# A change to a kernel

A Trainium2 kernel in raw Bass. Each change is traced through the code before it is run; then its result is given, and at the end why.

## The inputs

The reference program's inputs, by name, type and shape:

~~~text
L0_attn_x: float32 [8, 1024, 256]
L0_attn_W_in: float32 [768, 256]
L0_attn_W_out: float32 [256, 256]
L0_ffn_routing_W: float32 [8, 256]
L0_ffn_expert_bias: float32 [8]
L0_ffn_sW1: float32 [256, 128]
L0_ffn_sb1: float32 [128]
L0_ffn_sW2: float32 [128, 256]
L0_ffn_sb2: float32 [256]
L0_ffn_rW1: float32 [8, 256, 128]
L0_ffn_rb1: float32 [8, 128]
L0_ffn_rW2: float32 [8, 128, 256]
L0_ffn_rb2: float32 [8, 256]
L0_c: float32 [8, 256]
L0_wmod: float32 [256, 1536]
~~~

## The kernel

This version passes the check below. Parts that the changes do not touch are left out, as marked.

~~~python
import concourse.bass as bass
from concourse import mybir
from contextlib import ExitStack
import math
import numpy as np
B, S, D = 8, 1024, 256
P = 128
KD = D // P
H, DH = 16, 16
E = 8
NE = E + 1
K = 2
LOG1P = (2.0000000076817583, 0.666663216413768, 0.40024595230747134, 0.2796515774481493, 0.2815777836368378)
HID = 4 * D // E
CT = 512
NT = CT // P
CB = S // CT
# ... lines 18 to 22 left out
QS = 32
SPL = 2 * (3 * E + 1)
LQ = 2 * QS
NB = P // H
NW = 6
TB = CT // NB
# ... lines 29 to 46 left out
def constants():
    c = {k: np.zeros((P, n), np.float32) for k, n in CONSTS.items()}
    c["ident"] = np.eye(P, dtype=np.float32)
    ch = np.arange(P)
    for o in range(4):
        c["headsum"][ch, o * QS + o * HPH + ch // DH] = 1.0
    for (n, half), (g, r) in ROWS.items():
# ... lines 54 to 65 left out
def build(nc, x_d, w_in_d, w_out_d, rout_d, ebias_d, sw1_d, sb1_d, sw2_d, sb2_d,
# ... lines 67 to 73 left out
    with ctx:
        def sb(name, shape, dt=f32):
            return ctx.enter_context(nc.sbuf_tensor(name, shape, dt))
        def sem(name):
            return ctx.enter_context(nc.semaphore(name))
        const = sb("const", [P, sum(CONSTS.values())])
        cv, at = {}, 0
# ... lines 81 to 83 left out
        ident = cv["ident"]
        tie = cv["tie"].unsqueeze(1).to_broadcast([P, NT, E * E])
        PC = ("-half", "half", "one", "eps", "1/D", "e")
# ... lines 87 to 89 left out
        w1H = sb("w1H", [P, NE, KD, HID], f32r)
        w1L = sb("w1L", [P, NE, KD, HID], f32r)
        w2 = sb("w2", [P, NE, D])
        wo = sb("wo", [P, KD, D])
        wo_g = sb("wo_g", [P, KD, D])
        rt = sb("rt", [P, KD, 2, QS], f32r)
        r2 = sb("r2", [SPL, D], f32r)
        mods = sb("mods", [P, 4, KD, B])
        gates = sb("gates", [P, 2, D])
        gate_rows = nc.dram_tensor("gate_rows", [B, 2 * D], f32).ap()
        cf_rows = nc.dram_tensor("cf_rows", [E, CT], f32).ap()
        inv_rows = nc.dram_tensor("inv_rows", [H, CT], f32).ap()
        bqkv = sb("bqkv", [P, 6, B])
# ... lines 103 to 109 left out
        ms = sb("ms", [P, 2, 12, NT])
# ... lines 111 to 114 left out
        NF = 18
        feat = sb("feat", [P, NF, KD, CT])
        K0, K1, Q0, Q1, V0, KS, KT3, KA, KT5, QSQ, QT3, QA, QT5, W = range(14)
# ... lines 118 to 131 left out
        rest = sb("rest", [P, NT, E])
        split = sb("split", [P, NT, P // 2])
        cf = split[:, :, SPL:SPL + E]
        cfR = sb("cfR", [SPL, CT], f32r)
        cfT = sb("cfT", [P // 2, CT])
        cfw = sb("cfw", [P, NW, CT])
        NG = 3
# ... lines 139 to 159 stand in the diff
            at_late[0] += n
            return v
        w1f = [tmp_late(KD * HID).rearrange("p (k h) -> p k h", k=KD)] \
            + [x1[:, e // (E // 2), e % (E // 2)].rearrange("p (k h) -> p k h", k=KD) for e in range(E)]
        w1f_routed = x1.rearrange("p s t (k h) -> p (s t) k h", k=KD)
        b1_rows, b1T, eb = tmp_late(HID), tmp_late(NE), tmp_late(1)
        rtF = tmp_late(KD * QS).rearrange("p (k e) -> p k e", k=KD)
        r2f, r2h, r2l = tmp_late(D), tmp_late(D), tmp_late(D)
        assert at_late[0] <= NG * CT and NT * D == KD * HID * (E // 2)
        tr = [ctx.enter_context(nc.psum_tensor(f"tr{k}", [P, CT], f32)) for k in range(2)]
        ring = [ctx.enter_context(nc.psum_tensor(f"ring{k}", [P, CT], f32)) for k in range(2)]
        cfb = ctx.enter_context(nc.psum_tensor("cfb", [P, CT], f32))
        misc = ctx.enter_context(nc.psum_tensor("misc", [P, CT], f32))
        acc = [ctx.enter_context(nc.psum_tensor(f"acc{k}", [P, 2, D], f32)) for k in range(2)]
        x_loaded = [sem(f"x_loaded{p}") for p in range(CB)]
        x1_stored = [sem(f"x1_stored{p}") for p in range(CB)]
        stored = [sem(f"stored{p}") for p in range(CB)]
# ... lines 177 to 214 left out
        NLOG, NSOFT, NCF, NSPLIT, NMV = 7, 10, 3, 7, 11
        late_products, late_biases, late_weights = (sem(f"late_{n}") for n in ("bias_products", "biases", "weights"))
# ... lines 217 to 228 left out
        def number(i, p):
            return CB * i + p
# ... lines 231 to 242 left out
        HALVES = ["k0", "k1", "q0", "q1", "v0", "v1"]
        CHUNK0 = {u: (k, k % 2) for k, u in enumerate(HALVES)}
# ... lines 245 to 247 left out
        def xin_of(i, p):
            if isinstance(i, int):
                return xin[:, CB * (i % 2) + p]
            return xin[:, bass.ds(CB * (i % 2) + p, 1)].rearrange("p a t d -> p (a t) d")
        def col(t, i):
            return t[:, i:i + 1] if isinstance(i, int) else t[:, bass.ds(i, 1)]
        def gate(which):
            return gates[:, which:which + 1].to_broadcast([P, 2, D])
        def f(n):
            return feat[:, n]
        def k_(what, n):
            at = PC.index(what)
            return pool_c[:, at:at + 1].to_broadcast([P, n])
        def inv_std(pool, n, i, p):
            c = number(i, p)
            pool.wait_ge(stats_ready[n], c + 1)
            ge(pool, norm_ready[n], c)
            m0, m1, s0, s1 = (stats[:, n, :, k] for k in (1, 4, 2, 5))
            t = lambda k: ms[:, n, k]
            nc.gpsimd.tensor_tensor(t(0), m0, m1, ALU.add).then_inc(mv_steps[n], 1)
            nc.gpsimd.tensor_tensor(t(1), m0, m1, ALU.subtract).then_inc(mv_steps[n], 1)
            nc.gpsimd.tensor_tensor(t(2), s0, s1, ALU.add).then_inc(mv_steps[n], 1)
            pool.wait_ge(mv_steps[n], NMV * c + 3)
            nc.gpsimd.tensor_tensor(t(3), t(0), k_("half", NT), ALU.mult).then_inc(mv_steps[n], 1)
            nc.gpsimd.tensor_tensor(t(4), t(1), k_("half", NT), ALU.mult).then_inc(mv_steps[n], 1)
            nc.gpsimd.tensor_tensor(t(5), t(2), k_("1/D", NT), ALU.mult).then_inc(mv_steps[n], 1)
            pool.wait_ge(mv_steps[n], NMV * c + 6)
            nc.gpsimd.tensor_tensor(t(6), t(4), t(4), ALU.mult).then_inc(mv_steps[n], 1)
            nc.gpsimd.tensor_tensor(t(7), t(5), k_("eps", NT), ALU.add).then_inc(mv_steps[n], 1)
            pool.wait_ge(mv_steps[n], NMV * c + 8)
            nc.gpsimd.tensor_tensor(t(8), t(6), t(7), ALU.add).then_inc(mv_steps[n], 1)
            pool.wait_ge(mv_steps[n], NMV * c + 9)
            nc.gpsimd.tensor_tensor(t(9), t(8), k_("-half", NT), ALU.pow) \
                .then_inc(mv_steps[n], 1)
            nc.gpsimd.tensor_tensor(t(10), t(0), k_("-half", NT), ALU.mult).then_inc(mv_steps[n], 1)
            pool.wait_ge(mv_steps[n], NMV * c + 11)
            nc.gpsimd.tensor_tensor(t(11), t(10), t(9), ALU.mult).then_inc(rstd_ready[n], 1)
        def token_stats(dve, n, i, p):
            c = number(i, p)
            ge(dve, rstd_ready[n], c)
            if n == 0:
                dve.wait_ge(x_loaded[p], 16 * (i + 1))
            src = xin_of(i, p) if n == 0 else x1[:, p]
            for t in range(NT):
                if n == 1:
                    dve.wait_ge(x1_ready, 2 * c + 1 + t // 2)
                last = nc.vector.bn_stats(stats[:, n, t], src[:, t])
            last.then_inc(stats_ready[n], 1)
# ... lines 296 to 302 left out
        def normalise_second(act, i, p):
# ... lines 304 to 306 left out
            for t in range(NT):
                last = nc.scalar.activation(ntok[:, t], x1[:, p, t], ACT.Identity, bias=ms[:, 1, 11, t:t + 1],
                                            scale=ms[:, 1, 9, t:t + 1])
            last.then_inc(norm_ready[1], 1)
# ... lines 311 to 343 stand in the diff
                    value = {"-half": -0.5, "half": 0.5, "one": 1.0, "eps": EPS_LN, "1/D": 1.0 / D, "e": math.e}[what]
                    nc.gpsimd.memset(pool_c[:, n:n + 1], value).then_inc(s_pow, 1)
                nc.gpsimd.memset(split[:, :, :], 1.0).then_inc(s_pow, 1)
                nc.gpsimd.memset(zero[:, :], 0.0).then_inc(s_pow, 1)
                nc.gpsimd.memset(logT[:, :], 0.0).then_inc(s_pow, 1)
# ... lines 349 to 368 stand in the diff
                    for k in range(KD):
                        last = nc.scalar.activation(winT[:, k, m * P:(m + 1) * P], ring[m % 2][:, k * P:(k + 1) * P],
                                                    ACT.Copy, scale=0.25 if m < 4 else 1.0)
# ... lines 372 to 429 stand in the diff
                        pe.wait_ge(s_winT, m - 1)
                    for k in range(KD):
# ... lines 432 to 466 stand in the diff
            def store_x1(i, p):
                sp.wait_ge(x1_ready, 2 * number(i, p) + 2)
                sp.dma_start(o_v[i, p], x1[:, p]).then_inc(x1_stored[p], 16)
            def load_gate(i, which):
                sp.dma_start(gates[:, which], gate_rows[i, which * D:(which + 1) * D].partition_broadcast(P)) \
                    .then_inc(gate_loaded[which], 16)
# ... lines 473 to 481 left out
            def spread_weights(i, p):
# ... lines 483 to 485 left out
                sp.dma_start(cf_rows, cfT[SPL:SPL + E, :]).then_inc(cf_written, 16)
                ge(sp, hidw_ready, E * c)
                sp.wait_ge(cf_written, 16 * (c + 1))
                for n, (a, b) in enumerate(((0, 1), (1, NW))):
                    sp.dma_start(cfw[:, a:b], cf_rows[a:b].partition_broadcast(P)).then_inc(cf_spread[n], 16)
            def spread_last_weights(i, p):
                c = number(i, p)
                sp.wait_ge(hidw_ready, E * c + E - NW)
                sp.dma_start(cfw[:, 0:E - NW], cf_rows[NW:E].partition_broadcast(P)).then_inc(cf_spread[2], 16)
            def step(i, p, gb, loads):
# ... lines 496 to 504 left out
                if number(i, p) and number(i, p) <= CB * B:
                    spread_weights(*later(i, p, -1))
                if loads or i < B:
                    store_x1(i, p)
                if loads:
                    load(sp, i + 2, p)
                if number(i, p) and number(i, p) <= CB * B:
# ... lines 512 to 517 stand in the diff
                step(1, p, True, True)
            for i in range(2, B - 2):
                for p in range(CB):
                    step(i, p, True, True)
            for i in (B - 2, B - 1, B):
                for p in range(CB):
# ... lines 524 to 528 left out
        def _(pool):
            g = nc.gpsimd
            def weigh_order_5(i, p):
# ... lines 532 to 534 left out
                g.tensor_tensor(f(W + 4), f(KT5), f(V0), ALU.mult).then_inc(weighted5, 1)
            def add_orders(i, p, n):
# ... lines 537 to 544 left out
                g.dma_start(f(into), f(of), accum_op=ALU.add).then_inc(added[n], 16)
# ... lines 546 to 556 left out
                g.tensor_tensor(b, best[:, PL].rearrange("p t k -> p (t k)"), k_("half", NT * K),
                                ALU.pow).then_inc(score_ready, 1)
            def split_weights(i, p):
# ... lines 560 to 567 left out
                def copy(out, in_):
# ... lines 569 to 575 left out
                copy(split[:, :, E:2 * E], part[:, 1])
                h = SPL // 2
                copy(split[:, :, h:h + 3 * E], split[:, :, 0:3 * E])
                assert n[0] == NSPLIT, n
            def add_to_output(i, p):
                pool.wait_ge(x1_stored[p], 16 * (i + 1))
                pool.wait_ge(ffn_gated, 2 * number(i, p) + 2)
# ... lines 583 to 599 stand in the diff
                if st["attn"]:
                    add_orders(i, p, 2)
                if st["norm"]:
                    inv_std(pool, 0, *later(i, p, 2))
                if st["second"]:
                    scores(*later(i, p, -1))
# ... lines 606 to 611 stand in the diff
                for p in range(CB):
                    step(i, p, ALL)
            for i, p, st in LAST:
                step(i, p, st)
        @block.scalar
        def _(act):
            a = nc.scalar
            def highs(n, i, p):
                c = number(i, p)
                for k in range(KD):
                    act.wait_ge(transposed[n], 2 * c + k + 1)
                    out = n1H[:, k] if n == 0 else n2H[:, p, k]
                    a.activation(out, tr[k][:, :], ACT.Copy,
                                 scale=col(mods[:, 2 * n + 1, k], i)).then_inc(high_ready[n], 1)
            def copy_qkv(i, p, use, half):
                at, bank = use[half]
                m = HALVES.index(half)
                act.wait_ge(ring_filled, at + 1)
                if m >= 4:
                    ge(act, weighted, (ND - 1) * number(i, p))
                    ge(act, weighted5, number(i, p))
                a.activation(feat[:, (K0 + p, Q0 + p, V0)[m // 2], m % 2], ring[bank][:, :], ACT.Identity,
                             bias=col(bqkv[:, (2, 3, 0, 1, 4, 5)[m]], i)).then_inc(ring_copied, 1)
            def square(i, p, q, which):
                c = number(i, p)
                x, s, qa, qb = ((K0 + p, KS, KA, KT5), (Q0 + p, QSQ, QA, QT5))[q]
                if which == 0:
                    act.wait_ge(clipped, 2 * c + q + 1)
                    ge(act, summed, 2 * c - 1 + q)
                    if q == 0:
                        ge(act, weighted, (ND - 1) * c)
                        ge(act, weighted5, c)
                    else:
                        ge(act, products, ND * c)
                    a.activation(f(s), f(x), ACT.Square).then_inc(squares, 1)
                else:
                    act.wait_ge(squares, 6 * c + 3 * q + 1)
                    a.activation(f((qa, qb)[which - 1]), f(s), ACT.Square,
                                 bias=cv["biases"][:, which - 1:which]).then_inc(squares, 1)
# ... lines 651 to 661 left out
            def hidden(i, p, use, e):
                at, bank = use[f"e{e}"]
# ... lines 664 to 668 left out
            def copy_logits(i, p):
# ... lines 670 to 672 left out
                a.activation(logT[0:LQ, :], misc[0:LQ, :], ACT.Identity, bias=col(blog, i)).then_inc(logT_ready, 1)
            def combine_rows(i, p):
# ... lines 675 to 677 left out
                a.activation(cfT[QS:SPL + E, :], misc[QS:SPL + E, :], ACT.Copy).then_inc(cf_ready, 1)
                a.activation(cfR[:, :], misc[0:SPL, :], ACT.Copy).then_inc(cf_ready, 1)
            def step(i, p, st):
                use = ring_of(i, p, st)
                nxt, prev, exp = later(i, p, 1), later(i, p, -1), later(i, p, -2)
                qkv, attn_, second, ffn = st["qkv"], st["attn"], st["second"], st["ffn"]
                def silu(e):
                    if ffn:
                        hidden(*exp, use, e)
                def copy(half):
# ... lines 688 to 706 left out
                silu(5)
                copy("v0")
                copy("v1")
                silu(6)
                if qkv:
# ... lines 712 to 720 stand in the diff
                if p == 1 and (not isinstance(i, int) or i < B):
# ... lines 722 to 734 stand in the diff
                step(i, p, st)
            with act.Fori(1, B - 1) as i:
                for p in range(CB):
                    step(i, p, ALL)
# ... lines 739 to 741 left out
        def _(dve):
            v = nc.vector
            def lows(n, i, p):
                c = number(i, p)
                for k in range(KD):
# ... lines 747 to 749 left out
                    v.scalar_tensor_tensor(out=out, in0=tr[k][:, :], scalar=col(mods[:, 2 * n + 1, k], i),
                                           in1=hi.bitcast(f32), op0=ALU.mult, op1=ALU.subtract).then_inc(low_ready[n], 1)
            def clip(i, p, use, q):
                dve.wait_ge(ring_copied, use[("k1", "q1")[q]][0] + 1)
                x = (K0, Q0)[q] + p
                v.tensor_scalar(f(x), f(x), CLIP, -CLIP, ALU.min, ALU.max).then_inc(clipped, 1)
            def odd(i, p, q):
# ... lines 757 to 761 left out
                v.scalar_tensor_tensor(out=f(t3), in0=f(s), scalar=-0.75, in1=f(x),
                                       op0=ALU.add, op1=ALU.mult).then_inc(odd_ready, 1)
                v.scalar_tensor_tensor(out=f(t5), in0=f(t5), scalar=-0.078125, in1=f(x),
                                       op0=ALU.add, op1=ALU.mult).then_inc(odd_ready, 1)
# ... lines 766 to 768 left out
            def weigh(i, p, j):
                c = number(i, p)
                n = BY_WEIGHT[j]
                val = f(V0)
                if j == 1:
                    ge(dve, projected, 2 * c)
                if j == 0:
                    v.tensor_tensor(f(W), f(K0 + p), val, ALU.mult).then_inc(weighted, 1)
                elif n == 1 or n == 3:
                    v.scalar_tensor_tensor(out=f(W + n), in0=f(KS if n == 1 else KA), scalar=-0.5 if n == 1 else -0.125,
                                           in1=val, op0=ALU.add, op1=ALU.mult).then_inc(weighted, 1)
                else:
                    dve.wait_ge(odd_ready, 4 * c + 1)
                    v.tensor_tensor(f(W + n), f(KT3), val, ALU.mult).then_inc(weighted, 1)
# ... lines 783 to 795 left out
            def carry_over(i, p, k):
                if p == 0:
                    at, n, j = ((0, 2, 1), (3, 2, 3), (2, 1, 4))[k]
# ... lines 799 to 855 left out
            def logit_parts(i, p):
                c = number(i, p)
                at = NLOG * c
# ... lines 859 to 880 left out
            def softplus(i, p):
                c = number(i, p)
                at = NSOFT * c
# ... lines 884 to 895 left out
                for k, m in enumerate((3, 2, 1)):
                    dve.wait_ge(soft_steps, at + 5 + k)
                    v.scalar_tensor_tensor(out=b(PL), in0=b(PL), scalar=LOG1P[m], in1=b(Z2),
                                           op0=ALU.add, op1=ALU.mult).then_inc(soft_steps, 1)
                dve.wait_ge(soft_steps, at + 8)
                v.scalar_tensor_tensor(out=b(PL), in0=b(PL), scalar=LOG1P[0], in1=b(Z),
                                       op0=ALU.add, op1=ALU.mult).then_inc(soft_steps, 1)
                dve.wait_ge(soft_steps, at + 9)
                v.tensor_tensor(b(PL), b(PL), b(MX), ALU.add).then_inc(soft_steps, 1)
            def combine_weights(i, p):
# ... lines 906 to 908 left out
                for k in range(K):
                    v.scalar_tensor_tensor(out=route[:, (C0, C1)[k]], in0=route[:, RANK], scalar=float(k),
                                           in1=best[:, AC, :, k:k + 1].to_broadcast([P, NT, E]),
                                           op0=ALU.is_equal, op1=ALU.mult).then_inc(cf_steps, 1)
                dve.wait_ge(cf_steps, NCF * c + 2)
                v.tensor_tensor(cf, route[:, C0], route[:, C1], ALU.add).then_inc(cf_steps, 1)
            def weigh_hidden(i, p, use, e):
                c = number(i, p)
                dve.wait_ge(ring_copied, use[f"e{e}"][0] + 1)
                dve.wait_ge(cf_spread[0 if e == 1 else 1 if e <= NW else 2], 16 * (c + 1))
                v.tensor_tensor(hid[:, e % NG], hid[:, e % NG], cfw[:, (e - 1) % NW], ALU.mult).then_inc(hidw_ready, 1)
            def output(i, p):
                c = number(i, p)
                dve.wait_ge(expert_done, NE * c + NE)
                dve.wait_ge(gate_loaded[1], 16 * (i + 1))
                ge(dve, stored[1 - p], 16 * (i + p))
                for h in range(2):
                    v.tensor_tensor(fin[:, 2 * h:2 * h + 2], acc[h][:, :, :], gate(1), ALU.mult).then_inc(ffn_gated, 1)
            def step(i, p, st):
                use = ring_of(i, p, st)
                nxt, prev, exp, after2 = later(i, p, 1), later(i, p, -1), later(i, p, -2), later(i, p, 2)
                norm, qkv, attn_, second, ffn = (st[k] for k in ("norm", "qkv", "attn", "second", "ffn"))
                def expert(e):
                    if ffn:
                        weigh_hidden(*exp, use, e)
                if second:
                    residual(*prev)
# ... lines 936 to 948 stand in the diff
                    prefix(i, p, 1)
                if attn_:
                    carry_over(i, p, 0)
                if second:
                    lows(1, *prev)
                if attn_:
# ... lines 955 to 973 left out
                if qkv:
                    clip(*nxt, use, 0)
                    clip(*nxt, use, 1)
                expert(5)
                if second:
                    softplus(*prev)
                if attn_:
                    invert(i, p)
# ... lines 982 to 1006 stand in the diff
                nc.vector.tensor_tensor(r2l[0:SPL, :], r2f[0:SPL, :], r2[:, :].bitcast(f32), ALU.subtract).then_inc(s_r2, 1)
                nc.vector.tensor_scalar(r2h[0:SPL, :], r2[:, :].bitcast(f32), cv["rowmask"][0:SPL, 0:1], None,
                                        ALU.mult).then_inc(s_r2, 1)
                dve.wait_ge(s_r2, 3)
                nc.vector.scalar_tensor_tensor(out=r2[:, :], in0=r2l[0:SPL, :], scalar=cv["rowmask"][0:SPL, 1:2],
                                               in1=r2h[0:SPL, :], op0=ALU.mult, op1=ALU.add).then_inc(s_r2, 1)
            def biases_out():
                dve.wait_ge(late_products, 1)
# ... lines 1015 to 1024 stand in the diff
                if number(i, p) == 0:
                    biases_out()
                    dve.wait_ge(late_biases, 2)
                    dve.wait_ge(late_weights, 2)
            for p in range(CB):
# ... lines 1030 to 1036 left out
        def _(pe):
            mm = nc.tensor.matmul
# ... lines 1039 to 1056 left out
            def project(i, p, use, half):
                c = number(i, p)
                pe.wait_ge(high_ready[0], 2 * c + 2)
                pe.wait_ge(low_ready[0], 2 * c + 2)
                at, bank = use[half]
                ge(pe, ring_copied, at - 1)
                w = (2, 3, 0, 1, 4, 5)[HALVES.index(half)]
                cols = slice(w * P, (w + 1) * P)
                split_product(ring[bank][:, :], [winH[:, k, cols] for k in range(KD)],
                              [winL[:, k, cols] for k in range(KD)], halves(n1H), halves(n1L)).then_inc(ring_filled, 1)
# ... lines 1067 to 1101 left out
            def denominators(i, p):
# ... lines 1103 to 1105 left out
                for b in range(2):
                    for t in range(NT):
                        at = t * P + b * TB
# ... lines 1109 to 1133 left out
            def expert_up(i, p, use, e):
                at, bank = use[f"e{e}"]
                pe.wait_ge(ring_copied, at - 1)
# ... lines 1137 to 1145 left out
            def expert_down(i, p, use, e):
                c = number(i, p)
                if e:
                    pe.wait_ge(hidw_ready, E * c + e)
# ... lines 1150 to 1155 left out
            def step(i, p, st):
                use = ring_of(i, p, st)
                nxt, prev, exp = later(i, p, 1), later(i, p, -1), later(i, p, -2)
                qkv, attn_, second, ffn = st["qkv"], st["attn"], st["second"], st["ffn"]
                def expert(e):
                    if ffn:
                        if e + 2 < NE:
                            expert_up(*exp, use, e + 2)
                        expert_down(*exp, use, e)
                if ffn:
# ... lines 1166 to 1175 stand in the diff
                        project(*nxt, use, half)
                expert(1)
                if second:
                    transposes(1, *prev, behind_norm=qkv)
                expert(2)
# ... lines 1181 to 1189 left out
                if qkv:
                    project(*nxt, use, "v0")
                    project(*nxt, use, "v1")
                expert(4)
                if attn_:
                    denominators(i, p)
                expert(5)
# ... lines 1197 to 1215 stand in the diff
            pe.wait_ge(late_weights, 2)
            pe.wait_ge(in_w2, 32)
            pe.wait_ge(s_r2, 4)
            for p in range(CB):
                step(1, p, ALL)
            with pe.Fori(2, B - 1) as i:
                for p in range(CB):
# ... lines 1223 to 1244 left out
~~~

## The check

Each version is built for the chip and then run in the instruction-level simulator with its race detector on. The run must end, and the outputs must be finite and agree with the reference within bounds. A version can fail by a data race, a semaphore race, a deadlock, NaN or inf, wrong values, a read of memory that it has not written, or a refusal by the build. The simulator fills memory that was never written with NaN and refuses most reads of bytes that still belong to an earlier tile. The race detector takes semaphore waits and drains, with what follows from them, as order. Queue order serves between TensorE's matmuls and transposes, except in the row-tile case below; on another engine it does not order a compute instruction's write after an earlier compute instruction's read, whatever the distance. It also counts as data races, when nothing orders them, two engines on one PSUM bank and 32-partition quadrant, reads included; two matmuls from different row tiles of one tiling mode into one bank and quadrant; and two Pool instructions in which different Q7 cores both read or both write the same 16 partitions, the cores being counted from each operand's start partition. A wait on an engine's compute instruction covers its earlier compute instructions. Most reads of SBUF or PSUM bytes last written under another tensor's name are refused, padding included.

## Change 1, to the kernel above

~~~diff
--- before.py
+++ after.py
@@ -139,21 +139,22 @@
         hid = sb("hid", [P, NG, CT])
         fin = sb("fin", [P, NT, D])
         flat = feat[:, :, :, :].rearrange("p n h t -> p (n h t)")
-        used = [0]
+        def slot(n, size):
+            return flat[:, n * KD * CT:n * KD * CT + size]
+        win_rows = slot(KS, 6 * D).rearrange("p (m d) -> p m d", m=6)
+        wmod_a = slot(KA, KD * 2 * D).rearrange("p (k n) -> p k n", k=KD)
+        c_rows, silu_c, rt_rows = (slot(KT5, 3 * D)[:, n * D:(n + 1) * D] for n in range(3))
+        winT = slot(W, KD * 3 * D).rearrange("p (k e) -> p k e", k=KD)
+        wmod_b = [slot(K1, 4 * D), slot(Q1, 4 * D)]
+        spare, used = cfw.rearrange("p e t -> p (e t)"), [0]
         def tmp(n):
-            v = flat[:, used[0]:used[0] + n]
+            v = spare[:, used[0]:used[0] + n]
             used[0] += n
             return v
-        win_rows = tmp(6 * D).rearrange("p (m d) -> p m d", m=6)
-        winT = tmp(KD * 3 * D).rearrange("p (k e) -> p k e", k=KD)
         wout_rows = tmp(2 * D).rearrange("p (m d) -> p m d", m=2)
-        wmod = tmp(KD * 6 * D).rearrange("p (k n) -> p k n", k=KD)
-        c_rows = tmp(D)
-        silu_c = tmp(D)
         scT = tmp(KD * B).rearrange("p (k b) -> p k b", k=KD)
-        rt_rows = tmp(D)
-        gsign, gneg, gabs, gfull = tmp(2 * D), tmp(2 * D), tmp(2 * D), tmp(2 * D)
-        assert used[0] <= NF * KD * CT
+        graw, gsign, gabs, gfull = tmp(2 * D), tmp(2 * D), tmp(2 * D), tmp(2 * D)
+        assert used[0] <= NW * CT
         late, at_late = hid.rearrange("p g t -> p (g t)"), [0]
         def tmp_late(n):
             v = late[:, at_late[0]:at_late[0] + n]
@@ -311,33 +312,37 @@
         def load(sp, i, p):
             ge(sp, x_loaded[p], 16 * i)
             sp.dma_start(xin_of(i, p), x_v[i, p]).then_inc(x_loaded[p], 16)
+        in_c, in_wmod_b = sem("in_c"), sem("in_wmod_b")
         in_win, in_wout, in_small, in_const, in_wmod, in_w1, in_w2, in_r2, in_gates = (
             sem(f"in_{n}") for n in ("win", "wout", "small", "const", "wmod", "w1", "w2", "r2", "gate_rows"))
         s_tr = sem("setup_transposed")
         s_silu, s_scT = sem("setup_silu"), sem("setup_scT")
         s_hi, s_mods, s_modps, s_gps, s_g1, s_g2 = (sem(f"setup_{n}") for n in (
             "high_parts", "mods", "mod_products", "gate_products", "gate_sign", "gate_abs"))
+        s_late_mods, s_bqkv, s_graw = sem("late_mod_products"), sem("setup_qkv_biases"), sem("gates_copied")
+        s_woutT, s_scaled = sem("w_out_transposed"), sem("late_mods")
         s_bias, s_b1T, s_r2 = sem("setup_bias_products"), sem("setup_b1T"), sem("setup_r2")
         s_winT, s_rtT, s_wo, s_pow = sem("setup_winT"), sem("setup_rtT"), sem("setup_wo"), sem("setup_exponents")
         with nc.Block() as block:
             @block.sync
             def _(sp):
-                sp.dma_start(c_rows[0:B, :], c_d).then_inc(in_small, 16)
-                sp.dma_start(rt_rows[0:E, :], rout_d).then_inc(in_small, 16)
-                sp.dma_start(b1_rows[0:1, :], sb1_d.rearrange("(a h) -> a h", a=1)).then_inc(in_small, 16)
-                sp.dma_start(b1_rows[1:NE, :], rb1_d).then_inc(in_small, 16)
-                sp.dma_start(eb[0:E, :], ebias_d.rearrange("(e a) -> e a", a=1)).then_inc(in_small, 16)
                 sp.dma_start(win_rows, w_in_d.rearrange("(m p) d -> p m d", p=P)).then_inc(in_win, 16)
                 for p in range(CB):
                     load(sp, 0, p)
-                sp.dma_start(wmod, wmod_d.rearrange("(k p) n -> p k n", p=P)).then_inc(in_wmod, 16)
-                sp.dma_start(wout_rows, w_out_d.rearrange("(m p) d -> p m d", p=P)).then_inc(in_wout, 16)
                 sp.dma_start(w1f[0], sw1_d.rearrange("(k p) h -> p k h", p=P)).then_inc(in_w1, 16)
                 sp.dma_start(w1f_routed.rearrange("p e k h -> p (e k) h"),
                              rw1_d.rearrange("e (k p) h -> p (e k) h", p=P)).then_inc(in_w1, 16)
-                sp.wait_ge(s_g2, 1)
-                sp.dma_start(gate_rows, gfull[0:B, :]).then_inc(in_gates, 16)
-                sp.wait_ge(in_gates, 16)
+                for k in range(KD):
+                    sp.dma_start(wmod_b[k], wmod_d[k * P:(k + 1) * P, 2 * D:6 * D]).then_inc(in_wmod_b, 16)
+                sp.dma_start(wout_rows, w_out_d.rearrange("(m p) d -> p m d", p=P)).then_inc(in_wout, 16)
+                sp.dma_start(w2[:, 0], sw2_d).then_inc(in_w2, 16)
+                sp.dma_start(w2[:, 1:NE], rw2_d.rearrange("e h d -> h e d")).then_inc(in_w2, 16)
+                for half in range(2):
+                    r = half * (SPL // 2)
+                    for copy in range(3):
+                        sp.dma_start(r2f[r + copy * E:r + (copy + 1) * E, :], rb2_d).then_inc(in_r2, 16)
+                    sp.dma_start(r2f[r + 3 * E:r + 3 * E + 1, :],
+                                 sb2_d.rearrange("(a d) -> a d", a=1)).then_inc(in_r2, 16)
             @block.gpsimd
             def _(pool):
                 for n, what in enumerate(PC):
@@ -349,20 +354,17 @@
                 nc.gpsimd.memset(rtF, 0.0).then_inc(s_pow, 1)
                 nc.gpsimd.memset(blog[:, :], 0.0).then_inc(s_pow, 1)
                 pool.wait_ge(s_pow, len(PC) + 5)
-                for p in range(CB):
-                    inv_std(pool, 0, 0, p)
+                inv_std(pool, 0, 0, 0)
             @block.scalar
             def _(act):
+                act.dma_start(c_rows[0:B, :], c_d).then_inc(in_c, 16)
                 act.dma_start(const[:, :], const_d).then_inc(in_const, 16)
-                act.dma_start(w2[:, 0], sw2_d).then_inc(in_w2, 16)
-                act.dma_start(w2[:, 1:NE], rw2_d.rearrange("e h d -> h e d")).then_inc(in_w2, 16)
-                for half in range(2):
-                    r = half * (SPL // 2)
-                    for copy in range(3):
-                        act.dma_start(r2f[r + copy * E:r + (copy + 1) * E, :], rb2_d).then_inc(in_r2, 16)
-                    act.dma_start(r2f[r + 3 * E:r + 3 * E + 1, :],
-                                  sb2_d.rearrange("(a d) -> a d", a=1)).then_inc(in_r2, 16)
-                act.wait_ge(in_small, 5 * 16)
+                act.dma_start(wmod_a, wmod_d[:, 0:2 * D].rearrange("(k p) n -> p k n", p=P)).then_inc(in_wmod, 16)
+                act.dma_start(rt_rows[0:E, :], rout_d).then_inc(in_small, 16)
+                act.dma_start(b1_rows[0:1, :], sb1_d.rearrange("(a h) -> a h", a=1)).then_inc(in_small, 16)
+                act.dma_start(b1_rows[1:NE, :], rb1_d).then_inc(in_small, 16)
+                act.dma_start(eb[0:E, :], ebias_d.rearrange("(e a) -> e a", a=1)).then_inc(in_small, 16)
+                act.wait_ge(in_c, 16)
                 nc.scalar.activation(silu_c[0:B, :], c_rows[0:B, :], ACT.Silu).then_inc(s_silu, 1)
                 for m in range(6):
                     act.wait_ge(s_tr, 2 + m)
@@ -372,58 +374,26 @@
                     last.then_inc(s_winT, 1)
                 act.wait_ge(s_winT, 6)
                 nc.scalar.activation(winH[:, :, :], winT, ACT.Copy).then_inc(s_hi, 1)
-                for m in range(2):
-                    act.wait_ge(s_tr, 8 + m)
-                    for k in range(KD):
-                        last = nc.scalar.activation(wo[:, k, m * P:(m + 1) * P], ring[m % 2][:, k * P:(k + 1) * P],
-                                                    ACT.Copy)
-                    last.then_inc(s_wo, 1)
                 normalise_first(act, 0, 0)
-                act.wait_ge(in_w1, 32)
-                nc.scalar.activation(w1H[:, 0], w1f[0], ACT.Copy)
-                nc.scalar.activation(w1H[:, 1:NE], w1f_routed, ACT.Copy).then_inc(s_hi, 1)
-                act.wait_ge(s_wo, 2)
             @block.vector
             def _(dve):
                 dve.wait_ge(s_tr, 1)
                 nc.vector.tensor_copy(scT, tr[0][:, 0:KD * B].rearrange("p (k b) -> p k b", k=KD)).then_inc(s_scT, 1)
-                dve.wait_ge(s_pow, len(PC) + 5)
-                nc.vector.tensor_copy(rtF[:, :, 0:E], tr[0][:, 64:64 + KD * E].rearrange("p (k e) -> p k e", k=KD)).then_inc(s_rtT, 1)
-                nc.vector.tensor_copy(b1T, tr[0][:, 128:128 + NE]).then_inc(s_b1T, 1)
-                dve.wait_ge(s_rtT, 1)
-                nc.vector.tensor_copy(rt[:, :, 0], rtF).then_inc(s_rtT, 1)
-                dve.wait_ge(s_rtT, 2)
-                nc.vector.tensor_tensor(rt[:, :, 1], rtF, rt[:, :, 0].bitcast(f32), ALU.subtract).then_inc(s_rtT, 1)
                 token_stats(dve, 0, 0, 0)
-                token_stats(dve, 0, 0, 1)
                 dve.wait_ge(s_hi, 1)
                 nc.vector.tensor_tensor(winL[:, :, :], winT, winH[:, :, :].bitcast(f32), ALU.subtract)
                 dve.wait_ge(s_modps, 1)
-                mp = misc[:, 0:4 * KD * B].rearrange("p (v k b) -> p v k b", v=4, k=KD)
-                for v in range(4):
+                mp = misc[:, 0:2 * KD * B].rearrange("p (v k b) -> p v k b", v=2, k=KD)
+                for v in range(2):
                     last = nc.vector.tensor_scalar(mods[:, v], mp[:, v], float(v % 2), None, ALU.add)
                 last.then_inc(s_mods, 1)
-                dve.wait_ge(s_gps, 1)
-                g = acc[0][0:B].rearrange("p g d -> p (g d)")
-                nc.vector.tensor_scalar(gsign[0:B], g, 0.0, 2.0, ALU.is_ge, ALU.mult).then_inc(s_g1, 1)
-                nc.vector.tensor_scalar(gneg[0:B], g, -1.0, 0.25, ALU.mult, ALU.max).then_inc(s_g1, 1)
-                dve.wait_ge(s_g1, 2)
-                nc.vector.tensor_tensor(gabs[0:B], g, gneg[0:B], ALU.max).then_inc(s_g1, 1)
-                dve.wait_ge(s_g1, 3)
-                nc.vector.scalar_tensor_tensor(out=gfull[0:B], in0=gsign[0:B], scalar=-1.0, in1=gabs[0:B],
-                                               op0=ALU.add, op1=ALU.mult).then_inc(s_g2, 1)
-                dve.wait_ge(s_bias, 1)
-                nc.vector.tensor_copy(bqkv[:, :, :], misc[:, 128:128 + 6 * B].rearrange("p (m b) -> p m b", m=6))
             @block.tensor
             def _(pe):
                 pe.wait_ge(in_const, 16)
-                pe.wait_ge(in_small, 5 * 16)
                 pe.wait_ge(s_silu, 1)
                 for k in range(KD):
-                    nc.tensor.transpose(tr[0][:, k * B:(k + 1) * B], silu_c[0:B, k * P:(k + 1) * P], ident[0:B, 0:B])
-                    nc.tensor.transpose(tr[0][:, 64 + k * E:64 + (k + 1) * E], rt_rows[0:E, k * P:(k + 1) * P],
-                                        ident[0:E, 0:E])
-                nc.tensor.transpose(tr[0][:, 128:128 + NE], b1_rows[0:NE, :], ident[0:NE, 0:NE]).then_inc(s_tr, 1)
+                    last = nc.tensor.transpose(tr[0][:, k * B:(k + 1) * B], silu_c[0:B, k * P:(k + 1) * P], ident[0:B, 0:B])
+                last.then_inc(s_tr, 1)
                 pe.wait_ge(in_win, 16)
                 for m in range(6):
                     if m >= 2:
@@ -432,35 +402,20 @@
                         last = nc.tensor.transpose(ring[m % 2][:, k * P:(k + 1) * P], win_rows[:, m, k * P:(k + 1) * P],
                                                    ident)
                     last.then_inc(s_tr, 1)
-                pe.wait_ge(in_wout, 16)
-                for m in range(2):
-                    pe.wait_ge(s_winT, 5 + m)
-                    for k in range(KD):
-                        last = nc.tensor.transpose(ring[m % 2][:, k * P:(k + 1) * P], wout_rows[:, m, k * P:(k + 1) * P],
-                                                   ident)
-                    last.then_inc(s_tr, 1)
                 pe.wait_ge(in_wmod, 16)
                 pe.wait_ge(s_scT, 1)
-                for v, col in enumerate((0, 1, 3, 4)):
+                for v in range(2):
                     for ch in range(KD):
                         o = (v * KD + ch) * B
                         for k in range(KD):
-                            last = nc.tensor.matmul(misc[:, o:o + B], wmod[:, k, col * D + ch * P:col * D + (ch + 1) * P],
+                            last = nc.tensor.matmul(misc[:, o:o + B], wmod_a[:, k, v * D + ch * P:v * D + (ch + 1) * P],
                                                     scT[:, k], start=(k == 0), stop=(k == KD - 1))
                 last.then_inc(s_modps, 1)
-                gcols = wmod.rearrange("p k (s n) -> p k s n", s=2)[:, :, :, 2 * D:3 * D]
+                pe.wait_ge(in_small, 4 * 16)
                 for k in range(KD):
-                    last = nc.tensor.matmul(acc[0][0:B], scT[:, k], gcols[:, k], start=(k == 0), stop=(k == KD - 1))
-                last.then_inc(s_gps, 1)
-                pe.wait_ge(s_mods, 1)
-                pe.wait_ge(s_winT, 6)
-                pe.wait_ge(in_w1, 32)
-                pe.wait_ge(s_rtT, 1)
-                for m in range(6):
-                    for k in range(KD):
-                        last = nc.tensor.matmul(misc[:, 128 + m * B:128 + (m + 1) * B], winT[:, k, m * P:(m + 1) * P],
-                                         mods[:, 0, k], start=(k == 0), stop=(k == KD - 1))
-                last.then_inc(s_bias, 1)
+                    nc.tensor.transpose(tr[1][:, 64 + k * E:64 + (k + 1) * E], rt_rows[0:E, k * P:(k + 1) * P],
+                                        ident[0:E, 0:E])
+                nc.tensor.transpose(tr[1][:, 128:128 + NE], b1_rows[0:NE, :], ident[0:NE, 0:NE]).then_inc(s_tr, 1)
         block = ctx.enter_context(nc.Block())
         @block.sync
         def _(sp):
@@ -512,6 +467,9 @@
                     spread_last_weights(*later(i, p, -1))
             for p in range(CB):
                 load(sp, 1, p)
+            sp.wait_ge(s_g2, 1)
+            sp.dma_start(gate_rows, gfull[0:B, :]).then_inc(in_gates, 16)
+            sp.wait_ge(in_gates, 16)
             for p in range(CB):
                 step(0, p, False, True)
             for p in range(CB):
@@ -583,17 +541,35 @@
                 g.dma_start(o_v[i, p], fin[:, :, :], accum_op=ALU.add).then_inc(stored[p], 16)
             def scale_wo(i):
                 pool.wait_ge(gate_loaded[0], 16 * (i + 1))
+                if isinstance(i, int) and i == 0:
+                    pool.wait_ge(s_wo, 2)
                 ge(pool, projected, 2 * number(i, 0))
                 ga = gates[:, 0:1].to_broadcast([P, KD, D])
                 g.tensor_tensor(wo_g[:, :, :], wo[:, :, :], ga, ALU.mult).then_inc(wo_ready, 1)
+            def clip_gates():
+                pool.wait_ge(s_graw, 1)
+                g.tensor_scalar(gsign[0:B], graw[0:B], 0.0, 2.0, ALU.is_ge, ALU.mult).then_inc(s_g1, 1)
+                pool.wait_ge(s_g1, 1)
+                g.tensor_scalar(gsign[0:B], gsign[0:B], -1.0, None, ALU.add).then_inc(s_g1, 1)
+                pool.wait_ge(s_g1, 2)
+                g.tensor_tensor(gabs[0:B], graw[0:B], gsign[0:B], ALU.mult).then_inc(s_g1, 1)
+                pool.wait_ge(s_g1, 3)
+                g.tensor_scalar(gabs[0:B], gabs[0:B], 0.25, None, ALU.max).then_inc(s_g1, 1)
+                pool.wait_ge(s_g1, 4)
+                g.tensor_tensor(gfull[0:B], gsign[0:B], gabs[0:B], ALU.mult).then_inc(s_g2, 1)
             def step(i, p, st):
+                first = isinstance(i, int) and number(i, p) == 0
                 if st["second"]:
                     inv_std(pool, 1, *later(i, p, -1))
                 if st["attn"]:
                     weigh_order_5(i, p)
-                    if p == 0:
+                    if first:
+                        clip_gates()
+                    elif p == 0:
                         scale_wo(i)
                     add_orders(i, p, 0)
+                    if first:
+                        scale_wo(i)
                     add_orders(i, p, 1)
                 if st["second"]:
                     exps(*later(i, p, -1))
@@ -606,6 +582,7 @@
                     split_weights(*later(i, p, -1))
                 if st["ffn"]:
                     add_to_output(*later(i, p, -2))
+            inv_std(pool, 0, 0, 1)
             for i, p, st in FIRST:
                 step(i, p, st)
             with pool.Fori(1, B - 1) as i:
@@ -712,9 +689,9 @@
                     for which in range(3):
                         square(*nxt, 0, which)
                 silu(7)
+                silu(8)
                 if st["norm"]:
                     normalise_first(act, *later(i, p, 2))
-                silu(8)
                 if qkv:
                     for which in range(3):
                         square(*nxt, 1, which)
@@ -722,13 +699,33 @@
                     row_biases(i, use if ffn else None)
                 if second:
                     combine_rows(*prev)
+            def high_weights():
+                act.wait_ge(in_w1, 32)
+                a.activation(w1H[:, 0], w1f[0], ACT.Copy)
+                a.activation(w1H[:, 1:NE], w1f_routed, ACT.Copy).then_inc(s_hi, 1)
+            def late_copies():
+                act.wait_ge(s_gps, 1)
+                a.activation(graw[0:B], acc[0][0:B].rearrange("p g d -> p (g d)"), ACT.Copy).then_inc(s_graw, 1)
+                act.wait_ge(s_woutT, 1)
+                for m in range(2):
+                    a.activation(wo[:, :, m * P:(m + 1) * P], acc[1][:, m].rearrange("p (k c) -> p k c", k=KD),
+                                 ACT.Copy).then_inc(s_wo, 1)
             highs(0, 0, 0)
+            high_weights()
+            for n, half in enumerate(HALVES[:4]):
+                if n % 2 == 0:
+                    act.wait_ge(s_bqkv, n // 2 + 1)
+                copy_qkv(0, 0, CHUNK0, half)
+            square(0, 0, 0, 0)
+            act.wait_ge(s_bqkv, 3)
+            copy_qkv(0, 0, CHUNK0, "v0")
+            square(0, 0, 0, 1)
+            copy_qkv(0, 0, CHUNK0, "v1")
+            square(0, 0, 0, 2)
+            for which in range(3):
+                square(0, 0, 1, which)
             normalise_first(act, 0, 1)
-            for half in HALVES:
-                copy_qkv(0, 0, CHUNK0, half)
-            for q in range(2):
-                for which in range(3):
-                    square(0, 0, q, which)
+            late_copies()
             for i, p, st in FIRST:
                 if number(i, p) == 1:
                     act.wait_ge(late_biases, 2)
@@ -936,13 +933,16 @@
                     token_stats(dve, 1, *prev)
                 if attn_:
                     odd(i, p, 1)
+                    weigh(i, p, 0)
                 if qkv:
                     lows(0, *nxt)
-                expert(1)
-                if attn_:
-                    weigh(i, p, 0)
+                if attn_:
                     weigh(i, p, 1)
                     prefix(i, p, 0)
+                if isinstance(i, int) and number(i, p) == 0:
+                    late_mods()
+                expert(1)
+                if attn_:
                     weigh(i, p, 2)
                 expert(2)
                 if attn_:
@@ -982,25 +982,45 @@
                 expert(6)
                 if attn_:
                     prefix(i, p, 4)
+                expert(7)
                 if attn_:
                     carry_over(i, p, 2)
                     order_product(i, p, 4)
-                expert(7)
+                expert(8)
                 if second:
                     combine_weights(*prev)
                 if attn_:
                     finish_numerator(i, p)
-                expert(8)
-                if attn_:
                     divide(i, p)
                 if ffn:
                     output(*exp)
                 if qkv:
                     odd(*nxt, 0)
+            def qkv_biases(n):
+                dve.wait_ge(s_bias, n + 1)
+                m = (2, 0, 4)[n]
+                v.tensor_copy(bqkv[:, m:m + 2], misc[:, 128 + m * B:128 + (m + 2) * B].rearrange("p (m b) -> p m b", m=2)) \
+                    .then_inc(s_bqkv, 1)
+            def routing_weights():
+                dve.wait_ge(s_tr, 8)
+                v.tensor_copy(rtF[:, :, 0:E], tr[1][:, 64:64 + KD * E].rearrange("p (k e) -> p k e", k=KD)).then_inc(s_rtT, 1)
+                v.tensor_copy(b1T, tr[1][:, 128:128 + NE]).then_inc(s_b1T, 1)
+                dve.wait_ge(s_rtT, 1)
+                v.tensor_copy(rt[:, :, 0], rtF).then_inc(s_rtT, 1)
+                dve.wait_ge(s_rtT, 2)
+                v.tensor_tensor(rt[:, :, 1], rtF, rt[:, :, 0].bitcast(f32), ALU.subtract).then_inc(s_rtT, 1)
+            def late_mods():
+                dve.wait_ge(s_late_mods, 1)
+                mp = misc[:, 192:192 + 2 * KD * B].rearrange("p (v k b) -> p v k b", v=2, k=KD)
+                for n in range(2):
+                    last = v.tensor_scalar(mods[:, 2 + n], mp[:, n], float(n), None, ALU.add)
+                last.then_inc(s_scaled, 1)
             def low_weights():
+                dve.wait_ge(s_hi, 2)
                 nc.vector.tensor_tensor(w1L[:, 0], w1f[0], w1H[:, 0].bitcast(f32), ALU.subtract).then_inc(late_weights, 1)
                 nc.vector.tensor_tensor(w1L[:, 1:NE], w1f_routed, w1H[:, 1:NE].bitcast(f32),
                                         ALU.subtract).then_inc(late_weights, 1)
+            def second_bias_rows():
                 dve.wait_ge(in_r2, 8 * 16)
                 nc.vector.tensor_copy(r2[:, :], r2f[0:SPL, :]).then_inc(s_r2, 1)
                 dve.wait_ge(s_r2, 1)
@@ -1015,10 +1035,16 @@
                 v.tensor_tensor(b1.rearrange("p b m -> p m b"), cfb[:, 0:NE * B].rearrange("p (m b) -> p m b", m=NE),
                                 b1T.unsqueeze(2).to_broadcast([P, NE, B]), ALU.add).then_inc(late_biases, 1)
                 v.tensor_scalar(blog[0:E, :], cfb[0:E, 128:128 + B], eb[0:E, :], None, ALU.add).then_inc(late_biases, 1)
+            routing_weights()
             lows(0, 0, 0)
+            qkv_biases(0)
             low_weights()
-            for q in range(2):
-                clip(0, 0, CHUNK0, q)
+            qkv_biases(1)
+            clip(0, 0, CHUNK0, 0)
+            qkv_biases(2)
+            token_stats(dve, 0, 0, 1)
+            clip(0, 0, CHUNK0, 1)
+            second_bias_rows()
             odd(0, 0, 0)
             for i, p, st in FIRST:
                 step(i, p, st)
@@ -1166,10 +1192,10 @@
                     expert_up(*exp, use, 0)
                     expert_up(*exp, use, 1)
                     second_biases(*exp)
+                if isinstance(i, int) and number(i, p) == 0:
+                    late_products_of_mods()
                 if qkv:
                     transposes(0, *nxt)
-                if isinstance(i, int) and number(i, p) == 0:
-                    bias_products()
                 expert(0)
                 if qkv:
                     for half in HALVES[:4]:
@@ -1197,19 +1223,53 @@
                 expert(6)
                 expert(7)
                 expert(8)
+                if isinstance(i, int) and number(i, p) == 0:
+                    bias_products()
                 if attn_:
                     project_out(i, p)
                 if second:
                     combine_by_expert(*prev, attn_)
+            def qkv_bias_products(ms):
+                for m in ms:
+                    for k in range(KD):
+                        last = mm(misc[:, 128 + m * B:128 + (m + 1) * B], winT[:, k, m * P:(m + 1) * P],
+                                  mods[:, 0, k], start=(k == 0), stop=(k == KD - 1))
+                last.then_inc(s_bias, 1)
+            def late_products_of_mods():
+                pe.wait_ge(in_wmod_b, 32)
+                gcols = [wmod_b[k].rearrange("p (s n) -> p s n", s=4)[:, 0:4:3] for k in range(KD)]
+                for k in range(KD):
+                    last = mm(acc[0][0:B], scT[:, k], gcols[k], start=(k == 0), stop=(k == KD - 1))
+                last.then_inc(s_gps, 1)
+                pe.wait_ge(in_wout, 16)
+                for m in range(2):
+                    for k in range(KD):
+                        last = nc.tensor.transpose(acc[1][:, m, k * P:(k + 1) * P], wout_rows[:, m, k * P:(k + 1) * P], ident)
+                last.then_inc(s_woutT, 1)
+                for n in range(2):
+                    for ch in range(KD):
+                        o = 192 + (n * KD + ch) * B
+                        at = (n + 1) * D + ch * P
+                        for k in range(KD):
+                            last = mm(misc[:, o:o + B], wmod_b[k][:, at:at + P], scT[:, k], start=(k == 0), stop=(k == KD - 1))
+                last.then_inc(s_late_mods, 1)
             def bias_products():
+                pe.wait_ge(s_scaled, 1)
+                pe.wait_ge(in_w1, 32)
                 for e in range(NE):
                     for k in range(KD):
                         mm(cfb[:, e * B:(e + 1) * B], w1f[e][:, k], mods[:, 2, k], start=(k == 0), stop=(k == KD - 1))
                 for k in range(KD):
                     last = mm(cfb[0:E, 128:128 + B], rtF[:, k, 0:E], mods[:, 2, k], start=(k == 0), stop=(k == KD - 1))
                 last.then_inc(late_products, 1)
+            pe.wait_ge(s_rtT, 1)
             transposes(0, 0, 0)
-            for half in HALVES:
+            qkv_bias_products((2, 3))
+            project(0, 0, CHUNK0, "k0")
+            qkv_bias_products((0, 1))
+            project(0, 0, CHUNK0, "k1")
+            qkv_bias_products((4, 5))
+            for half in HALVES[2:]:
                 project(0, 0, CHUNK0, half)
             for i, p, st in FIRST:
                 step(i, p, st)
~~~

### Trace

1. The diff, in its order:
   - Setup buffers: `win_rows`, `wmod_a`, `c_rows`/`silu_c`/`rt_rows`, `winT` and `wmod_b` move to fixed slots of `feat`. `wout_rows`, `scT`, `graw`, `gsign`, `gabs`, `gfull` move to `cfw`.
   - New semaphores `in_c`, `in_wmod_b`, `s_late_mods`, `s_bqkv`, `s_graw`, `s_woutT`, `s_scaled`.
   - Setup block: DMAs are reordered between sync and scalar. The gate, w_out and qkv-bias work leaves it.
   - Main sync: `gate_rows` is stored before step 0.
   - Pool: `clip_gates`, a later `scale_wo`, and `inv_std(pool, 0, 0, 1)`.
   - Scalar: `high_weights`, `late_copies`, interleaved first copies, and `silu(8)` earlier.
   - Vector: `qkv_biases`, `routing_weights`, `late_mods`, `second_bias_rows`, and some expert calls moved.
   - TensorE: `qkv_bias_products` and `late_products_of_mods` on `misc`, `acc[0]`, `acc[1]`. `bias_products` moves to near the end of the step, before `project_out`.

2. Slot sizes. One feature is KD*CT = 1024 elements. `win_rows` takes 1536 from slot 5, so slots 5 and half of 6. `wmod_a` is 2*512 = 1024, exactly slot 7. The three rows take 768 of slot 8. `winT` takes 1536 from slot 13, into half of 14. `wmod_b` is 1024 each in slots 1 and 3. Nothing overlaps. In `cfw`, 512 + 16 + 4*512 = 2576 is below 3072.

3. Column selection. `wmod_b[k]` holds columns 2D to 6D. `[:, 0:4:3]` picks blocks 0 and 3, that is 2D:3D and 5D:6D, which are the columns the old `gcols` picked. `at = (n + 1) * D` gives 3D and 4D, the old 3 and 4. The added constants `float(n)` are 0 and 1, as before for v = 2, 3. The values agree.

4. Can K1 be overwritten while `wmod_b` is read? `feat[:, K1]` is written by the copies for (0, 1), which wait on `ring_filled` from `project(*nxt, ...)`. Those matmuls come after `late_products_of_mods` on TensorE, where the Trainium skill's TensorE page says matmuls complete in program order. That wait covers the reads.

5. Can `weigh(0, 0, 0)` overwrite `winT` (slot W) too early? VectorE ran `qkv_biases(2)` before it, which waits `s_bias` >= 3, after all three product groups. Closed.

6. Deadlock through the gates? Pool's `clip_gates` needs `s_graw`. ACT's `late_copies` needs `s_gps`, which TensorE gives at the head of step (0,0) once `in_wmod_b` = 32. ACT reaches it after `normalise_first(act, 0, 1)`, which needs Pool's `inv_std` and VectorE's `token_stats(dve, 0, 0, 1)`, both ahead of their steps. Sync then waits `s_g2`, after the loads. The printed lines hold no cycle.

7. Gate arithmetic on Pool: sign = 2*(g>=0)-1, magnitude = max(g*sign, 0.25), product sign*magnitude. Operands are SBUF only, since ACT copies `acc[0]` into `graw` first. Each step waits for the previous one. Legal.

8. `wo` from `acc[1][:, m]`: ACT waits `s_woutT`, and Pool waits `s_wo` >= 2 when i is 0. The transposes write `[:, m, k*P...]`, which matches the `(k c)` reading.

9. Now `misc`. TensorE's order in the prologue is `transposes(0, 0, 0)`, `qkv_bias_products((2, 3))`, `project k0`, `qkv_bias_products((0, 1))`, `project k1`, `qkv_bias_products((4, 5))`. The columns are 144:160, 128:144 and 160:176. All are in one 2 KiB bank and on all 128 partitions.
   VectorE's order is `lows(0, 0, 0)`, `qkv_biases(0)` (waits `s_bias` 1, reads `misc` 144:160), `low_weights()`, `qkv_biases(1)` (waits 2), and so on.
   Question: does anything place the read in `qkv_biases(0)` before TensorE's writes of group (0, 1)? `qkv_bias_products` contains no wait. Between the two groups, `project k0` waits `high_ready[0]` >= 2, `low_ready[0]` >= 2 and `ring_copied` >= at - 1 = -1. `low_ready[0]` = 2 is raised by `lows`, before the VectorE copy, so it does not cover the copy. `high_ready` comes from ACT's `highs(0, 0, 0)`, which also says nothing of it.

10. The other direction: the read waits only `s_bias` >= 1, so it does not follow group (0, 1), whose increment makes 2. `s_bqkv` is waited on only by ACT in the printed lines. The two accesses are unordered in both directions, on the same bank and quadrants. Disjoint columns do not help: the Trainium skill's PSUM page says a different address in the same bank and quadrant still collides, so guarding must be by bank.

11. The same for group (4, 5). `project k1` has at = 1 and needs `ring_copied` >= 0. So `qkv_biases(1)`, which stands after the long `low_weights()` subtraction on VectorE, has nothing before TensorE's write of 160:176. `low_weights` also waits `s_hi` 2 from ACT, so the copy can easily be late, although it could instead come after group (4, 5) in time.

12. `late_products_of_mods` writes `misc` 192:224 at the head of step (0,0). The last project, v1, has at = 5 and waits `ring_copied` >= 4, reached after q1, which implies only `s_bqkv` >= 2. The read in `qkv_biases(2)` is again unordered with it. The helpers `split_product` and `transposes` are left out. `split_product` is passed only operands, and the removed setup code had an explicit `pe.wait_ge(s_mods, 1)` before reusing `misc`.

13. Others, briefly: `routing_weights` reads `tr[1]` while `transposes(0, 0, 0)` would write it. TensorE's `wait_ge(s_rtT, 1)` covers only the copy to `rtF`, not the following `v.tensor_copy(b1T, tr[1][:, 128:128 + NE])`. This is the same kind of unordered bank access on `tr[1]`, unless a left-out line of `transposes` waits for more.

14. Weighing: the arithmetic, storage and progress hold. The unordered VectorE reads against TensorE writes in bank `misc` exist on every schedule as far as semaphores go, and the detector counts shared bank and quadrant. They arise in the prologue, before any output. The forecast is a data race on PSUM.

Verdict before the run: it fails with a data race (chance of passing: 7 in 100).

### Result

The version failed with a data race.

~~~text
PsumBankConflict: PSUM bank conflict (core 0): PE WRITE(tr1) and the earlier DVE READ(tr1) both use PSUM bank 1, partitions 0-31, and nothing orders them: the earlier instruction is DVE instruction #10 and engine PE is only synchronized with DVE instructions through #9.
Prior Instruction I-1981 : DVE TensorCopy out=[dt.float32@hid_set+384:[[1536, 128], [1, 9]]] in=[dt.float32@tr1_set+128:[[512, 128], [1, 9]]]  update:S[setup_b1T]++1
Current Instruction I-3767 :  PE Matmult out=[dt.float32@tr1_set:[[512, 128], [1, 128]]] in=[dt.float32@const_set:[[389, 128], [1, 128]], dt.float32@ntok_set+128:[[1024, 128], [1, 128]]] start_tensor_calc=True stop_tensor_calc=True is_transpose=True tile_size=(128, 128) tile_position=(0, 0) 
~~~

## Trying a fix

Step 13 found it: DVE instruction #10 is the `b1T` copy, `s_rtT` reaches only #9, and PE's transpose writes `tr1`. PE must wait `s_b1T`. Steps 9, 11 and 12 give the same slip on `misc`: it needs `s_bqkv` 1, 2 and 3.

~~~diff
--- before.py
+++ after.py
@@ -1247,4 +1247,5 @@
                         last = nc.tensor.transpose(acc[1][:, m, k * P:(k + 1) * P], wout_rows[:, m, k * P:(k + 1) * P], ident)
                 last.then_inc(s_woutT, 1)
+                pe.wait_ge(s_bqkv, 3)
                 for n in range(2):
                     for ch in range(KD):
@@ -1264,9 +1265,12 @@
                 last.then_inc(late_products, 1)
             pe.wait_ge(s_rtT, 1)
+            pe.wait_ge(s_b1T, 1)
             transposes(0, 0, 0)
             qkv_bias_products((2, 3))
             project(0, 0, CHUNK0, "k0")
+            pe.wait_ge(s_bqkv, 1)
             qkv_bias_products((0, 1))
             project(0, 0, CHUNK0, "k1")
+            pe.wait_ge(s_bqkv, 2)
             qkv_bias_products((4, 5))
             for half in HALVES[2:]:
~~~

Each wait puts a VectorE read of `tr[1]` or `misc` before TensorE's next write there. The counts match: one increment of `s_b1T`, three of `s_bqkv`. Each awaited copy needs only products and projections that TensorE issues before the wait, so the printed lines give no cycle. The remaining risk is a conflict the first one hid, likely around `late_mods` or the left-out `denominators`, whose bank is not printed. A pass is more likely than not. Chance of passing: 70 in 100.

The patched version passed the check.

The run passes, so the added order suffices; it was not run on a chip, and neither the `s_b1T` wait nor the three `s_bqkv` waits were tested alone. The four waits cure by ordering each read before the next write. Group (4, 5) now also follows `low_weights`, which stands before `qkv_biases(1)` on VectorE. `s_rtT` >= 2 would also cover the `tr[1]` reads. "needs only products and projections" is false: `low_weights` also waits `s_hi` 2, which ScalarE raises after the `in_w1` loads, and `clip(0, 0, CHUNK0, 0)`, ahead of `qkv_biases(2)`, waits `ring_copied` 2, also from ScalarE. The printed lines still give no cycle. The `denominators` risk was a guess at left-out lines.

## Why change 1 failed

The rule in the check and on the Trainium skill's PSUM page goes by bank and 32-partition quadrant, so disjoint columns do not help. In the passing kernel these reads stood in the setup block (the `b1T` read on `tr[0]`), whose end lay before the transposes; that this end orders the engines is likely, not printed.

A chip can be harmed (not run): the PSUM page reports `PSUM_COLLISION` and wrong read data when the two overlap in time.

The trace in hindsight. Step 14 rests its forecast on bank `misc`, while the message names `tr1`. Step 13 had the real pair, with the right wait and copy, but ranked it behind and left it open on a left-out line of `transposes`; the result settles that nothing there covers it. `transposes(0, 0, 0)` also precedes group (0, 1), so `tr1` is met first.

The `misc` races of steps 9 to 12 hold by the printed waits, but no run showed them: the patched version closed them in the same try. Steps 9, 11 and 12 also rest on the left-out `split_product`, which `project` calls between the read groups and the next writes, holding no wait that covers the reads.

To carry over. When reads of a PSUM bank are moved out of a finished block to stand ahead of a TensorE write, check that the writer's wait reaches the last earlier read of that bank and 32-partition quadrant, not merely the first, even where the columns are disjoint.
